# A change to a kernel

A Trainium2 kernel in Tile. Each change is traced through the code before it is run; then its result is given, and at the end why.

## The kernel

This version passes the check below.

~~~python
from contextlib import ExitStack
import concourse.bass as bass
import concourse.tile as tile
from concourse import mybir
from concourse._compat import with_exitstack
from concourse.masks import make_identity
FP = mybir.dt.float32
BF = mybir.dt.bfloat16
HF = mybir.dt.float16
AF = mybir.ActivationFunctionType
OP = mybir.AluOpType
AX = mybir.AxisListType
PSUM = bass.MemoryType.PSUM
P = 128
D = 256
KC = D // P
QB = 4
QW = QB * P
CW = 1024
FAR = -1.0e30
LOWEST = -3.0e38
EPS = 1e-5
@with_exitstack
def kernel_body(
    ctx: ExitStack,
    tc: tile.TileContext,
    x: bass.AP,
    adj: bass.AP,
    adjT: bass.AP,
    w0: bass.AP,
    a0: bass.AP,
    wq1: bass.AP,
    bq1: bass.AP,
    wk1: bass.AP,
    bk1: bass.AP,
    wv1: bass.AP,
    bv1: bass.AP,
    w2: bass.AP,
    a2: bass.AP,
    wq3T: bass.AP,
    wk3T: bass.AP,
    out: bass.AP,
):
    nc = tc.nc
    N = x.shape[0]
    NT = N // P
    NB = N // QW
    NCH = N // CW
    CT = CW // P
    const = ctx.enter_context(tc.tile_pool(name="const", bufs=1))
    feat = ctx.enter_context(tc.tile_pool(name="feat", bufs=1))
    ident = const.tile([P, P], FP, name="ident")
    make_identity(nc, ident)
    eps = const.tile([P, 1], FP, name="eps")
    nc.vector.memset(eps, EPS)
    X = feat.tile([P, NT, D + 1], FP, name="X")
    xv = x.rearrange("(t p) d -> p t d", p=P)
    for b in range(NB):
        nc.sync.dma_start(X[:, b * QB:(b + 1) * QB, :D], xv[:, b * QB:(b + 1) * QB, :])
    nc.vector.memset(X[:, :, D:], 1.0)
    stats = feat.tile([P, NT, 2], FP, name="stats")
    rstd = feat.tile([P, NT], FP, name="rstd")
    def load_w(pool, w, name):
        sb = pool.tile([P, KC, w.shape[1]], FP, name=name)
        nc.scalar.dma_start(sb, w.rearrange("(c p) f -> p c f", p=P))
        return sb
    def spread(pool, ap, dims, shape, name):
        sb = pool.tile(shape, FP, name=name)
        nc.scalar.dma_start(sb, bass.AP(tensor=ap.tensor, offset=ap.offset, ap=[[0, P]] + dims))
        return sb
    def transposed_block(sb, ps, b):
        xT = sb.tile([P, KC, QW], FP, name="xT")
        for c in range(KC):
            pt = ps.tile([P, QB, P], FP, name="px")
            for k in range(QB):
                nc.tensor.transpose(pt[:, k, :], X[:, b * QB + k, c * P:(c + 1) * P], ident)
            if c % 2:
                nc.scalar.copy(xT[:, c, :], pt.rearrange("p k i -> p (k i)"))
            else:
                nc.vector.tensor_copy(xT[:, c, :], pt.rearrange("p k i -> p (k i)"))
        return xT
    def row_stats(sb, y, t):
        st = sb.tile([P, 6], FP, name="bn")
        nc.vector.bn_stats(st, y)
        nc.vector.bn_aggr(stats[:, t, :], st)
    def finish_stats():
        nc.scalar.activation(rstd, stats[:, :, 1], AF.Sqrt, bias=eps)
        nc.vector.reciprocal(rstd, rstd)
    def normalise(y, t):
        nc.vector.tensor_scalar(y, y, stats[:, t, 0:1], rstd[:, t:t + 1], OP.subtract, OP.mult)
    def layernorm():
        finish_stats()
        for t in range(NT):
            normalise(X[:, t, :D], t)
    def weighted_sum(ps, sb, acc, z, V, h, d, H, c, n):
        g = n // P
        for s in range(CW // n):
            pt = ps.tile([P, g, P], FP, name="pz")
            j0 = c * CT + s * g
            for k in range(g):
                nc.tensor.transpose(pt[:, k, :], z[:, (j0 + k) * P:(j0 + k + 1) * P], ident)
            zT = sb.tile([P, g, P], FP, name="zT")
            if (c * (CW // n) + s) % 2:
                nc.scalar.copy(zT, pt)
            else:
                nc.vector.tensor_copy(zT, pt)
            for k in range(g):
                j = j0 + k
                nc.tensor.matmul(acc[:, h * d:(h + 1) * d], zT[:, k, :], V[:, j, h * d:(h + 1) * d],
                                 start=(h == 0 and j == 0), stop=(h == H - 1 and j == NT - 1),
                                 skip_group_check=True)
    def pipelined(units, first, pieces, second, last, lag):
        ready = []
        for u in units:
            first(u)
            for c in range(NCH):
                pieces(u, c)
                ready.append((u, c))
                if len(ready) > lag:
                    second(*ready.pop(0))
            last(u)
        for r in ready:
            second(*r)
    def additive_attention(w, a_src, a_dst, H, slope):
        d = D // H
        with ExitStack() as lay:
            keep = lay.enter_context(tc.tile_pool(name="ga_keep", bufs=1))
            Wh = keep.tile([P, NT, D], FP, name="Wh")
            src = keep.tile([P, NT, H], FP, name="src")
            dst = keep.tile([P, NT, H], FP, name="dst")
            dst_row = keep.tile([P, H, N], FP, name="dst_row")
            with tc.tile_pool(name="ga_w", bufs=1) as wp, \
                 tc.tile_pool(name="ga_in", bufs=2) as sb, \
                 tc.tile_pool(name="ga_ps", bufs=2, space=PSUM) as ps:
                w_sb = load_w(wp, w, "w_sb")
                src_w = spread(wp, *a_src, [P, H, d], "src_w")
                dst_w = spread(wp, *a_dst, [P, H, d], "dst_w")
                for b in range(NB):
                    xT = transposed_block(sb, ps, b)
                    for k in range(QB):
                        t = b * QB + k
                        pw = ps.tile([P, D], FP, name="pw")
                        for c in range(KC):
                            nc.tensor.matmul(pw, xT[:, c, k * P:(k + 1) * P], w_sb[:, c, :],
                                             start=(c == 0), stop=(c == KC - 1))
                        nc.scalar.copy(Wh[:, t, :], pw)
                        wh = Wh[:, t, :].rearrange("p (h d) -> p h d", h=H)
                        for vec, to in ((src_w, src), (dst_w, dst)):
                            prod = sb.tile([P, H, d], FP, name="prod")
                            nc.vector.tensor_tensor(prod, wh, vec, OP.mult)
                            nc.vector.tensor_reduce(to[:, t, :], prod, AX.X, OP.add)
                for h in range(H):
                    for c in range(NCH):
                        pb = ps.tile([P, CT, P], FP, name="pb")
                        for k in range(CT):
                            t = c * CT + k
                            nc.tensor.transpose(pb[:, k, :], dst[:, t, h:h + 1].to_broadcast([P, P]), ident)
                        nc.scalar.copy(dst_row[:, h, c * CW:(c + 1) * CW], pb.rearrange("p k i -> p (k i)"))
            zp = lay.enter_context(tc.tile_pool(name="ga_z", bufs=2))
            sb = lay.enter_context(tc.tile_pool(name="ga_sb", bufs=2))
            ps = lay.enter_context(tc.tile_pool(name="ga_pz", bufs=2, space=PSUM))
            pa = lay.enter_context(tc.tile_pool(name="ga_pa", bufs=2, space=PSUM))
            far, den, acc, z, sh = {}, {}, {}, {}, {}
            def first(u):
                t, h = u
                if h == 0:
                    far[t] = sb.tile([P, N], BF, name="far")
                    nc.gpsimd.dma_start(far[t], adj[t * P:(t + 1) * P, :], max_dma_last_dim=8192)
                    nc.vector.tensor_scalar(far[t], far[t], -1.0, -FAR, OP.add, OP.mult)
                    den[t] = sb.tile([P, H, NCH], FP, name="den")
                z[u] = zp.tile([P, N], FP, name="z")
                top = sb.tile([P, 1], FP, name="top")
                nc.vector.tensor_tensor_reduce(z[u], dst_row[:, h, :], far[t], 1.0, LOWEST,
                                               OP.add, OP.max, top)
                s = src[:, t, h:h + 1]
                e = sb.tile([P, 1], FP, name="e")
                nc.vector.tensor_add(e, top, s)
                m = sb.tile([P, 1], FP, name="m")
                nc.vector.scalar_tensor_tensor(m, e, slope, e, OP.mult, OP.max)
                hi = sb.tile([P, 1], FP, name="hi")
                nc.vector.tensor_sub(hi, s, m)
                lo = sb.tile([P, 1], FP, name="lo")
                nc.vector.scalar_tensor_tensor(lo, s, slope, m, OP.mult, OP.subtract)
                sh[u] = hi, lo
            def scores(u, c):
                hi, lo = sh[u]
                zc = z[u][:, c * CW:(c + 1) * CW]
                low = sb.tile([P, CW], FP, name="low")
                nc.scalar.activation(low, zc, AF.Identity, bias=lo, scale=slope)
                nc.vector.scalar_tensor_tensor(zc, zc, hi, low, OP.add, OP.max)
                nc.scalar.activation(zc, zc, AF.Exp, accum_out=den[u[0]][:, u[1], c:c + 1])
            def sums(u, c):
                t, h = u
                if h == 0 and c == 0:
                    acc[t] = pa.tile([P, D], FP, name="acc")
                weighted_sum(ps, sb, acc[t], z[u], Wh, h, d, H, c, CW)
                if h == H - 1 and c == NCH - 1:
                    rden = sb.tile([P, H], FP, name="rden")
                    nc.vector.tensor_reduce(rden, den[t], AX.X, OP.add)
                    nc.vector.reciprocal(rden, rden)
                    o = sb.tile([P, D], FP, name="o")
                    nc.vector.tensor_tensor(o.rearrange("p (h d) -> p h d", h=H),
                                            acc[t].rearrange("p (h d) -> p h d", h=H),
                                            rden.unsqueeze(2).to_broadcast([P, H, d]), OP.mult)
                    neg = sb.tile([P, D], FP, name="neg")
                    nc.vector.tensor_scalar_min(neg, o, 0.0)
                    nc.scalar.activation(neg, neg, AF.Exp)
                    nc.vector.tensor_scalar_max(o, o, 0.0)
                    nc.vector.scalar_tensor_tensor(o, neg, -1.0, o, OP.add, OP.add)
                    nc.vector.tensor_add(X[:, t, :D], X[:, t, :D], o)
                    row_stats(sb, X[:, t, :D], t)
            pipelined([(t, h) for t in range(NT) for h in range(H)], first, scores, sums, lambda u: None, 2)
            layernorm()
    def multi_head_attention():
        H = 4
        d = D // H
        HP = P // d
        with ExitStack() as lay:
            keep = lay.enter_context(tc.tile_pool(name="mh_keep", bufs=1))
            zp = lay.enter_context(tc.tile_pool(name="mh_z", bufs=3))
            sb = lay.enter_context(tc.tile_pool(name="mh_sb", bufs=2))
            kT = keep.tile([P, KC, N], FP, name="kT")
            V = keep.tile([P, NT, D], FP, name="V")
            wq_sb = load_w(keep, wq1, "wq_sb")
            bq_sb = keep.tile([P, KC], FP, name="bq_sb")
            nc.scalar.dma_start(bq_sb, bq1)
            qscale = d ** -0.5
            nc.vector.tensor_scalar_mul(bq_sb, bq_sb, qscale)
            with tc.tile_pool(name="mh_w", bufs=1) as wp, \
                 tc.tile_pool(name="mh_ps", bufs=2, space=PSUM) as ps:
                wk_sb = load_w(wp, wk1, "wk_sb")
                wv_sb = load_w(wp, wv1, "wv_sb")
                bk_sb = wp.tile([P, KC], FP, name="bk_sb")
                nc.scalar.dma_start(bk_sb, bk1)
                bv_sb = spread(wp, bv1, [[1, D]], [P, D], "bv_sb")
                for b in range(NB):
                    xT = transposed_block(sb, ps, b)
                    for o in range(KC):
                        pk = ps.tile([P, QW], FP, name="pk")
                        for c in range(KC):
                            nc.tensor.matmul(pk, wk_sb[:, c, o * P:(o + 1) * P], xT[:, c, :],
                                             start=(c == 0), stop=(c == KC - 1))
                        nc.scalar.activation(kT[:, o, b * QW:(b + 1) * QW], pk, AF.Identity,
                                             bias=bk_sb[:, o:o + 1])
                    for k in range(QB):
                        pv = ps.tile([P, D], FP, name="pv")
                        for c in range(KC):
                            nc.tensor.matmul(pv, xT[:, c, k * P:(k + 1) * P], wv_sb[:, c, :],
                                             start=(c == 0), stop=(c == KC - 1))
                        nc.vector.tensor_add(V[:, b * QB + k, :], pv, bv_sb)
            pq = lay.enter_context(tc.tile_pool(name="mh_pq", bufs=2, space=PSUM))
            ps = lay.enter_context(tc.tile_pool(name="mh_pz", bufs=2, space=PSUM))
            pa = lay.enter_context(tc.tile_pool(name="mh_pa", bufs=1, space=PSUM))
            px = lay.enter_context(tc.tile_pool(name="mh_px", bufs=1, space=PSUM))
            qT, far, den, acc, z, top = {}, {}, {}, {}, {}, {}
            def first(u):
                t, h = u
                b = t // QB
                if h == 0 and t % QB == 0:
                    xT = transposed_block(sb, px, b)
                    qT[b] = sb.tile([P, KC, QW], FP, name="qT")
                    for o in range(KC):
                        p = px.tile([P, QW], FP, name="px")
                        for c in range(KC):
                            nc.tensor.matmul(p, wq_sb[:, c, o * P:(o + 1) * P], xT[:, c, :],
                                             start=(c == 0), stop=(c == KC - 1))
                        nc.scalar.activation(qT[b][:, o, :], p, AF.Identity,
                                             bias=bq_sb[:, o:o + 1], scale=qscale)
                if h == 0:
                    far[t] = sb.tile([P, N], HF, name="far")
                    nc.gpsimd.dma_start(far[t], adjT[t * P:(t + 1) * P, :], max_dma_last_dim=8192)
                    nc.vector.tensor_scalar(far[t], far[t], -1.0, 10000.0, OP.add, OP.mult)
                    den[t] = sb.tile([P, H], FP, name="den")
                z[u] = zp.tile([P, N], FP, name="z")
                top[u] = sb.tile([P, NCH], FP, name="top")
            def scores(u, c):
                t, h = u
                r = slice((h % HP) * d, (h % HP + 1) * d)
                i = t % QB
                p = pq.tile([P, CW], FP, name="p")
                for s in range(CW // 512):
                    j = c * CW + s * 512
                    nc.tensor.matmul(p[:, s * 512:(s + 1) * 512], qT[t // QB][r, h // HP, i * P:(i + 1) * P],
                                     kT[r, h // HP, j:j + 512], start=True, stop=True)
                nc.vector.tensor_tensor_reduce(z[u][:, c * CW:(c + 1) * CW], p, far[t][:, c * CW:(c + 1) * CW],
                                               1.0, LOWEST, OP.add, OP.max, top[u][:, c:c + 1])
            def exps(u):
                t, h = u
                neg = sb.tile([P, 1], FP, name="neg")
                nc.vector.tensor_reduce(neg, top[u], AX.X, OP.max, negate=True)
                nc.scalar.activation(z[u], z[u], AF.Exp, bias=neg, accum_out=den[t][:, h:h + 1])
            def sums(u, c):
                t, h = u
                if h == 0 and c == 0:
                    acc[t] = pa.tile([P, D], FP, name="acc")
                weighted_sum(ps, sb, acc[t], z[u], V, h, d, H, c, 512)
                if h == H - 1 and c == NCH - 1:
                    rden = sb.tile([P, H], FP, name="rden")
                    nc.vector.reciprocal(rden, den[t])
                    o = sb.tile([P, D], FP, name="o")
                    nc.vector.tensor_tensor(o.rearrange("p (h d) -> p h d", h=H),
                                            acc[t].rearrange("p (h d) -> p h d", h=H),
                                            rden.unsqueeze(2).to_broadcast([P, H, d]), OP.mult)
                    nc.vector.tensor_add(X[:, t, :D], X[:, t, :D], o)
                    row_stats(sb, X[:, t, :D], t)
            pipelined([(t, h) for t in range(NT) for h in range(H)], first, scores, sums, exps, NCH + 1)
            layernorm()
    def cosine_attention():
        MJ = 8
        with ExitStack() as lay:
            keep = lay.enter_context(tc.tile_pool(name="co_keep", bufs=1))
            T = {n: keep.tile([P, N], FP, name=f"{n}T") for n in "qk"}
            Y = keep.tile([P, NT, D], FP, name="Y")
            with tc.tile_pool(name="co_w", bufs=1) as wp, \
                 tc.tile_pool(name="co_in", bufs=2) as sb, \
                 tc.tile_pool(name="co_ps", bufs=2, space=PSUM) as ps:
                w_sb = {"q": load_w(wp, wq3T, "wq3"), "k": load_w(wp, wk3T, "wk3")}
                rows = {n: wp.tile([P, NT, P], FP, name=f"{n}rows") for n in "qk"}
                norm = wp.tile([P, 2, NT], FP, name="norm")
                for b in range(NB):
                    xT = transposed_block(sb, ps, b)
                    for k in range(QB):
                        t = b * QB + k
                        for i, n in enumerate("qk"):
                            pr = ps.tile([P, P], FP, name="pr")
                            for c in range(KC):
                                nc.tensor.matmul(pr, xT[:, c, k * P:(k + 1) * P], w_sb[n][:, c, :],
                                                 start=(c == 0), stop=(c == KC - 1))
                            nc.vector.tensor_copy(rows[n][:, t, :], pr)
                            sq = sb.tile([P, P], FP, name="sq")
                            nc.scalar.activation(sq, pr, AF.Square, accum_out=norm[:, i, t:t + 1])
                nc.scalar.activation(norm, norm, AF.Sqrt)
                nc.vector.tensor_scalar_max(norm, norm, 1e-4)
                nc.vector.reciprocal(norm, norm)
                for i, n in enumerate("qk"):
                    for t in range(NT):
                        nc.vector.tensor_scalar_mul(rows[n][:, t, :], rows[n][:, t, :], norm[:, i, t:t + 1])
                    for b in range(NB):
                        pt = ps.tile([P, QB, P], FP, name="px")
                        for k in range(QB):
                            nc.tensor.transpose(pt[:, k, :], rows[n][:, b * QB + k, :], ident)
                        nc.scalar.copy(T[n][:, b * QW:(b + 1) * QW], pt.rearrange("p k i -> p (k i)"))
            sb = lay.enter_context(tc.tile_pool(name="co_sb", bufs=3))
            ps = lay.enter_context(tc.tile_pool(name="co_pz", bufs=3, space=PSUM))
            pa = lay.enter_context(tc.tile_pool(name="co_pa", bufs=1, space=PSUM))
            edges = adjT.rearrange("(t p) i -> p t i", p=P)
            mask, acc, prob = {}, {}, {}
            def weights(u):
                b, j = u
                cols = slice(b * QW, (b + 1) * QW)
                if j % MJ == 0:
                    mask[b, j // MJ] = sb.tile([P, MJ, QW], BF, name="mask")
                    nc.gpsimd.dma_start(mask[b, j // MJ], edges[:, j:j + MJ, cols])
                p = ps.tile([P, QW], FP, name="p")
                nc.tensor.matmul(p, T["q"][:, j * P:(j + 1) * P], T["k"][:, cols], start=True, stop=True)
                prob[u] = sb.tile([P, QW], FP, name="prob")
                nc.scalar.activation(prob[u], p, AF.Exp)
                nc.vector.tensor_tensor(prob[u], prob[u], mask[b, j // MJ][:, j % MJ, :], OP.mult)
            def sums(u):
                b, j = u
                if j == 0:
                    acc[b] = [pa.tile([P, D + 1], FP, name=f"acc{k}") for k in range(QB)]
                for k in range(QB):
                    nc.tensor.matmul(acc[b][k], prob[u][:, k * P:(k + 1) * P], X[:, j, :],
                                     start=(j == 0), stop=(j == NT - 1))
                if j < NT - 1:
                    return
                for k in range(QB):
                    t = b * QB + k
                    den = acc[b][k][:, D:]
                    some = sb.tile([P, 1], FP, name="some")
                    nc.vector.tensor_scalar(some, den, 0.0, None, OP.is_gt)
                    own = sb.tile([P, 1], FP, name="own")
                    nc.vector.tensor_scalar(own, some, -0.5, 2.0, OP.mult, OP.add)
                    safe = sb.tile([P, 1], FP, name="safe")
                    nc.vector.tensor_scalar(safe, some, -1.0, 1.0, OP.mult, OP.add)
                    nc.vector.tensor_add(safe, safe, den)
                    nc.vector.reciprocal(safe, safe)
                    half = sb.tile([P, 1], FP, name="half")
                    nc.vector.scalar_tensor_tensor(half, safe, 0.5, some, OP.mult, OP.mult)
                    nc.vector.tensor_scalar_mul(Y[:, t, :], X[:, t, :D], own)
                    nc.vector.scalar_tensor_tensor(Y[:, t, :], acc[b][k][:, :D], half, Y[:, t, :],
                                                   OP.mult, OP.add)
                    row_stats(sb, Y[:, t, :], t)
            units = [(b, j) for b in range(NB) for j in range(NT)]
            LAG = 2
            for i in range(len(units) + LAG):
                if i < len(units):
                    weights(units[i])
                if i >= LAG:
                    sums(units[i - LAG])
            finish_stats()
            ov = out.rearrange("(t p) d -> p t d", p=P)
            for b in range(NB):
                for k in range(QB):
                    normalise(Y[:, b * QB + k, :], b * QB + k)
                nc.sync.dma_start(ov[:, b * QB:(b + 1) * QB, :], Y[:, b * QB:(b + 1) * QB, :])
    d0 = a0.shape[1] // 2
    src0 = [[2 * d0, 4], [1, d0]]
    additive_attention(w0, (a0, src0), (a0[:, d0:], src0), 4, 0.2)
    multi_head_attention()
    additive_attention(w2, (a2, [[D, 1], [1, D]]), (a2[D:], [[D, 1], [1, D]]), 1, 0.01)
    cosine_attention()
def kernel(**inputs):
    import numpy as np
    import concourse.bacc as bacc
    from concourse.bass_utils import run_bass_kernel_spmd
    given = {name: np.asarray(a) for name, a in inputs.items()}
    arrays = {
        "x": given["x"],
        "adj": given["adj"],
        "adjT": given["adj"].T,
        "w0": given["L0_gnn_W"],
        "a0": given["L0_gnn_a"],
        "wq1": given["L1_gnn_Wq"],
        "bq1": given["L1_gnn_bq"].reshape(KC, P).T,
        "wk1": given["L1_gnn_Wk"],
        "bk1": given["L1_gnn_bk"].reshape(KC, P).T,
        "wv1": given["L1_gnn_Wv"],
        "bv1": given["L1_gnn_bv"],
        "w2": given["L2_gnn_W"],
        "a2": given["L2_gnn_a"].reshape(2 * D),
        "wq3T": given["L3_gnn_Wq"].T,
        "wk3T": given["L3_gnn_Wk"].T,
    }
    arrays = {f"in_{name}": np.ascontiguousarray(a) for name, a in arrays.items()}
    nc = bacc.Bacc("TRN2", target_bir_lowering=False, num_devices=1)
    args = [nc.dram_tensor(name, a.shape, mybir.dt.from_np(a.dtype), kind="ExternalInput").ap()
            for name, a in arrays.items()]
    out = nc.dram_tensor("out", arrays["in_x"].shape, FP, kind="ExternalOutput").ap()
    with tile.TileContext(nc) as tc:
        kernel_body(tc, *args, out)
    return run_bass_kernel_spmd(nc, [arrays], core_ids=[0]).results[0]["out"]
~~~

## The check

Each version is built for the chip and then run in the instruction-level simulator with its race detector on. The run must end, and the outputs must be finite and agree with the reference within bounds. A version can fail by a data race, a semaphore race, a deadlock, NaN or inf, wrong values, a read of memory that it has not written, or a refusal by the build. The simulator fills memory that was never written with NaN and refuses most reads of bytes that still belong to an earlier tile. Tile gives a tile its slot at its first write; tiles of one tag take their slots in the order in which the code first writes them, while other ready work may be reordered; a deadlock over slots is found when the kernel is built. The race detector takes semaphore waits and drains, with what follows from them, as order. Queue order serves between TensorE's matmuls and transposes, except in the row-tile case below; on another engine it does not order a compute instruction's write after an earlier compute instruction's read, whatever the distance. It also counts as data races, when nothing orders them, two engines on one PSUM bank and 32-partition quadrant, reads included; two matmuls from different row tiles of one tiling mode into one bank and quadrant; and two Pool instructions in which different Q7 cores both read or both write the same 16 partitions, the cores being counted from each operand's start partition. A wait on an engine's compute instruction covers its earlier compute instructions. Most reads of SBUF or PSUM bytes last written under another tensor's name are refused, padding included.

## Change 1, to the kernel above

~~~diff
--- before.py
+++ after.py
@@ -6,7 +6,7 @@
 from concourse.masks import make_identity
 FP = mybir.dt.float32
 BF = mybir.dt.bfloat16
-HF = mybir.dt.float16
+I32 = mybir.dt.int32
 AF = mybir.ActivationFunctionType
 OP = mybir.AluOpType
 AX = mybir.AxisListType
@@ -20,6 +20,7 @@
 FAR = -1.0e30
 LOWEST = -3.0e38
 EPS = 1e-5
+ROOM = 60.0
 @with_exitstack
 def kernel_body(
     ctx: ExitStack,
@@ -214,96 +215,141 @@
     def multi_head_attention():
         H = 4
         d = D // H
-        HP = P // d
+        MJ = 4
         with ExitStack() as lay:
             keep = lay.enter_context(tc.tile_pool(name="mh_keep", bufs=1))
-            zp = lay.enter_context(tc.tile_pool(name="mh_z", bufs=3))
-            sb = lay.enter_context(tc.tile_pool(name="mh_sb", bufs=2))
             kT = keep.tile([P, KC, N], FP, name="kT")
+            qT = keep.tile([P, KC, N], FP, name="qT")
             V = keep.tile([P, NT, D], FP, name="V")
-            wq_sb = load_w(keep, wq1, "wq_sb")
-            bq_sb = keep.tile([P, KC], FP, name="bq_sb")
-            nc.scalar.dma_start(bq_sb, bq1)
+            ones = keep.tile([P, P], FP, name="ones")
+            nc.vector.memset(ones, 1.0)
+            shift = keep.tile([P, 1], FP, name="shift")
             qscale = d ** -0.5
-            nc.vector.tensor_scalar_mul(bq_sb, bq_sb, qscale)
             with tc.tile_pool(name="mh_w", bufs=1) as wp, \
+                 tc.tile_pool(name="mh_in", bufs=2) as sb, \
                  tc.tile_pool(name="mh_ps", bufs=2, space=PSUM) as ps:
-                wk_sb = load_w(wp, wk1, "wk_sb")
-                wv_sb = load_w(wp, wv1, "wv_sb")
-                bk_sb = wp.tile([P, KC], FP, name="bk_sb")
-                nc.scalar.dma_start(bk_sb, bk1)
+                w_sb = {n: load_w(wp, w, f"w{n}_sb") for n, w in (("q", wq1), ("k", wk1), ("v", wv1))}
+                b_sb = {}
+                for n, bias in (("q", bq1), ("k", bk1)):
+                    b_sb[n] = wp.tile([P, KC], FP, name=f"b{n}_sb")
+                    nc.scalar.dma_start(b_sb[n], bias)
+                nc.vector.tensor_scalar_mul(b_sb["q"], b_sb["q"], qscale)
                 bv_sb = spread(wp, bv1, [[1, D]], [P, D], "bv_sb")
+                big = {n: wp.tile([P, NB, KC], FP, name=f"{n}big") for n in "qk"}
                 for b in range(NB):
                     xT = transposed_block(sb, ps, b)
-                    for o in range(KC):
-                        pk = ps.tile([P, QW], FP, name="pk")
-                        for c in range(KC):
-                            nc.tensor.matmul(pk, wk_sb[:, c, o * P:(o + 1) * P], xT[:, c, :],
-                                             start=(c == 0), stop=(c == KC - 1))
-                        nc.scalar.activation(kT[:, o, b * QW:(b + 1) * QW], pk, AF.Identity,
-                                             bias=bk_sb[:, o:o + 1])
+                    for n, to, scale in (("k", kT, 1.0), ("q", qT, qscale)):
+                        for o in range(KC):
+                            pk = ps.tile([P, QW], FP, name="pk")
+                            for c in range(KC):
+                                nc.tensor.matmul(pk, w_sb[n][:, c, o * P:(o + 1) * P], xT[:, c, :],
+                                                 start=(c == 0), stop=(c == KC - 1))
+                            part = to[:, o, b * QW:(b + 1) * QW]
+                            nc.scalar.activation(part, pk, AF.Identity, bias=b_sb[n][:, o:o + 1], scale=scale)
+                            nc.vector.tensor_reduce(big[n][:, b, o:o + 1], part, AX.X, OP.max,
+                                                    apply_absolute_value=True)
                     for k in range(QB):
                         pv = ps.tile([P, D], FP, name="pv")
                         for c in range(KC):
-                            nc.tensor.matmul(pv, xT[:, c, k * P:(k + 1) * P], wv_sb[:, c, :],
+                            nc.tensor.matmul(pv, xT[:, c, k * P:(k + 1) * P], w_sb["v"][:, c, :],
                                              start=(c == 0), stop=(c == KC - 1))
                         nc.vector.tensor_add(V[:, b * QB + k, :], pv, bv_sb)
-            pq = lay.enter_context(tc.tile_pool(name="mh_pq", bufs=2, space=PSUM))
-            ps = lay.enter_context(tc.tile_pool(name="mh_pz", bufs=2, space=PSUM))
+                top = {}
+                for n in "qk":
+                    top[n] = wp.tile([P, KC], FP, name=f"{n}top")
+                    nc.vector.tensor_reduce(top[n], big[n].rearrange("p b o -> p o b"), AX.X, OP.max)
+                nc.vector.tensor_tensor(top["q"], top["q"], top["k"], OP.mult)
+                most = wp.tile([P, KC * KC], FP, name="most")
+                for r in range(KC):
+                    half = slice(r * d, (r + 1) * d)
+                    pm = ps.tile([P, KC], FP, name="pk")
+                    nc.tensor.matmul(pm, ones[half, :], top["q"][half, :], start=True, stop=True)
+                    nc.vector.tensor_copy(most[:, r * KC:(r + 1) * KC], pm)
+                nc.vector.tensor_reduce(shift, most, AX.X, OP.max)
+                nc.vector.tensor_scalar(shift, shift, -1.0, ROOM, OP.mult, OP.add)
+                nc.vector.tensor_scalar_min(shift, shift, 0.0)
+            sb = lay.enter_context(tc.tile_pool(name="mh_sb", bufs=3))
+            mp = lay.enter_context(tc.tile_pool(name="mh_mask", bufs=3))
+            ap = lay.enter_context(tc.tile_pool(name="mh_acc", bufs=1))
+            ps = lay.enter_context(tc.tile_pool(name="mh_pz", bufs=3, space=PSUM))
             pa = lay.enter_context(tc.tile_pool(name="mh_pa", bufs=1, space=PSUM))
-            px = lay.enter_context(tc.tile_pool(name="mh_px", bufs=1, space=PSUM))
-            qT, far, den, acc, z, top = {}, {}, {}, {}, {}, {}
-            def first(u):
-                t, h = u
-                b = t // QB
-                if h == 0 and t % QB == 0:
-                    xT = transposed_block(sb, px, b)
-                    qT[b] = sb.tile([P, KC, QW], FP, name="qT")
-                    for o in range(KC):
-                        p = px.tile([P, QW], FP, name="px")
-                        for c in range(KC):
-                            nc.tensor.matmul(p, wq_sb[:, c, o * P:(o + 1) * P], xT[:, c, :],
-                                             start=(c == 0), stop=(c == KC - 1))
-                        nc.scalar.activation(qT[b][:, o, :], p, AF.Identity,
-                                             bias=bq_sb[:, o:o + 1], scale=qscale)
-                if h == 0:
-                    far[t] = sb.tile([P, N], HF, name="far")
-                    nc.gpsimd.dma_start(far[t], adjT[t * P:(t + 1) * P, :], max_dma_last_dim=8192)
-                    nc.vector.tensor_scalar(far[t], far[t], -1.0, 10000.0, OP.add, OP.mult)
-                    den[t] = sb.tile([P, H], FP, name="den")
-                z[u] = zp.tile([P, N], FP, name="z")
-                top[u] = sb.tile([P, NCH], FP, name="top")
-            def scores(u, c):
-                t, h = u
-                r = slice((h % HP) * d, (h % HP + 1) * d)
-                i = t % QB
-                p = pq.tile([P, CW], FP, name="p")
-                for s in range(CW // 512):
-                    j = c * CW + s * 512
-                    nc.tensor.matmul(p[:, s * 512:(s + 1) * 512], qT[t // QB][r, h // HP, i * P:(i + 1) * P],
-                                     kT[r, h // HP, j:j + 512], start=True, stop=True)
-                nc.vector.tensor_tensor_reduce(z[u][:, c * CW:(c + 1) * CW], p, far[t][:, c * CW:(c + 1) * CW],
-                                               1.0, LOWEST, OP.add, OP.max, top[u][:, c:c + 1])
-            def exps(u):
-                t, h = u
-                neg = sb.tile([P, 1], FP, name="neg")
-                nc.vector.tensor_reduce(neg, top[u], AX.X, OP.max, negate=True)
-                nc.scalar.activation(z[u], z[u], AF.Exp, bias=neg, accum_out=den[t][:, h:h + 1])
-            def sums(u, c):
-                t, h = u
-                if h == 0 and c == 0:
-                    acc[t] = pa.tile([P, D], FP, name="acc")
-                weighted_sum(ps, sb, acc[t], z[u], V, h, d, H, c, 512)
-                if h == H - 1 and c == NCH - 1:
-                    rden = sb.tile([P, H], FP, name="rden")
-                    nc.vector.reciprocal(rden, den[t])
-                    o = sb.tile([P, D], FP, name="o")
-                    nc.vector.tensor_tensor(o.rearrange("p (h d) -> p h d", h=H),
-                                            acc[t].rearrange("p (h d) -> p h d", h=H),
-                                            rden.unsqueeze(2).to_broadcast([P, H, d]), OP.mult)
-                    nc.vector.tensor_add(X[:, t, :D], X[:, t, :D], o)
-                    row_stats(sb, X[:, t, :D], t)
-            pipelined([(t, h) for t in range(NT) for h in range(H)], first, scores, sums, exps, NCH + 1)
+            edges = adj.rearrange("(t p) i -> p t i", p=P)
+            mask, acc, prob, den = {}, {}, {}, {}
+            def weights(u):
+                b, j = u
+                cols = slice(b * QW, (b + 1) * QW)
+                m = b, j // MJ
+                if j % MJ == 0:
+                    mask[m] = mp.tile([P, MJ, QW], I32, name="mask")
+                    nc.sync.dma_start(mask[m], edges[:, j:j + MJ, cols])
+                if j == 0:
+                    den[b] = ap.tile([P, 3, KC * QW], FP, name="den")
+                for c in range(KC):
+                    p = ps.tile([P, KC, QW], FP, name="p")
+                    for r in range(KC):
+                        half = slice(r * d, (r + 1) * d)
+                        nc.tensor.matmul(p[:, r, :], kT[half, c, j * P:(j + 1) * P], qT[half, c, cols],
+                                         start=True, stop=True)
+                    nc.scalar.activation(p, p, AF.Exp, bias=shift)
+                    z = prob[b, j, c] = sb.tile([P, KC, QW], FP, name="prob")
+                    nc.vector.tensor_tensor(z, p, mask[m][:, j % MJ, :].unsqueeze(1).to_broadcast([P, KC, QW]),
+                                            OP.mult)
+                    part, eng = (0, nc.gpsimd) if c == 0 else (2, nc.gpsimd) if j % 4 == 3 else (1, nc.vector)
+                    to = den[b][:, part, :]
+                    flat = z.rearrange("p r i -> p (r i)")
+                    if j == 0 or (part == 2 and j == 3):
+                        eng.tensor_copy(to, flat)
+                    else:
+                        eng.tensor_tensor(to, to, flat, OP.add)
+            def sums(u):
+                b, j = u
+                if j == 0:
+                    acc[b] = pa.tile([P, KC, QW], FP, name="acc")
+                for c in range(KC):
+                    for r in range(KC):
+                        h = KC * c + r
+                        nc.tensor.matmul(acc[b][r * d:(r + 1) * d, c, :], V[:, j, h * d:(h + 1) * d],
+                                         prob[b, j, c][:, r, :], start=(j == 0), stop=(j == NT - 1))
+                if j == NT - 1:
+                    s = acc[b, "sb"] = ap.tile([P, KC, QW], FP, name="accS")
+                    nc.scalar.copy(s[:, 0, :], acc[b][:, 0, :])
+                    nc.vector.tensor_copy(s[:, 1, :], acc[b][:, 1, :])
+            def outputs(b):
+                s = acc[b, "sb"]
+                pd = ps.tile([P, QB, H], FP, name="p")
+                for k in range(QB):
+                    for h in range(H):
+                        lo = (h % KC) * QW + k * P
+                        parts = (0,) if h < KC else (1, 2)
+                        for n in parts:
+                            nc.tensor.matmul(pd[:, k, h:h + 1], den[b][:, n, lo:lo + P], ones[:, 0:1],
+                                             start=(n == parts[0]), stop=(n == parts[-1]))
+                rden = ap.tile([P, QB, H], FP, name="rden")
+                nc.vector.reciprocal(rden, pd)
+                po = ps.tile([P, QB, D], FP, name="p")
+                for k in range(QB):
+                    for c in range(KC):
+                        nc.tensor.transpose(po[:, k, c * P:(c + 1) * P], s[:, c, k * P:(k + 1) * P], ident)
+                o = ap.tile([P, QB, D], FP, name="o")
+                nc.vector.tensor_tensor(o.rearrange("p k (h d) -> p (k h) d", h=H),
+                                        po.rearrange("p k (h d) -> p (k h) d", h=H),
+                                        rden.rearrange("p k h -> p (k h)").unsqueeze(2).to_broadcast([P, QB * H, d]),
+                                        OP.mult)
+                y = X[:, b * QB:(b + 1) * QB, :D]
+                nc.vector.tensor_tensor(y, y, o, OP.add)
+                for k in range(QB):
+                    row_stats(sb, X[:, b * QB + k, :D], b * QB + k)
+            units = [(b, j) for b in range(NB) for j in range(NT)]
+            LAG = 1
+            for i in range(len(units) + LAG):
+                if i < len(units):
+                    weights(units[i])
+                if i >= LAG:
+                    u = units[i - LAG]
+                    sums(u)
+                    if u[1] == 1 and u[0]:
+                        outputs(u[0] - 1)
+            outputs(NB - 1)
             layernorm()
     def cosine_attention():
         MJ = 8
~~~

### Trace

**Step 1. Hunks, in order.**
- Constants: `HF` goes, `I32` comes, `ROOM = 60.0` is added.
- `mh_keep`: `qT` [P,KC,N], `ones`, `shift` are added; `wq_sb`, `bq_sb` move out; `HP` becomes `MJ = 4`; pools `mh_z` and the early `mh_sb` go.
- Projection block: pools `mh_w`, `mh_in`, `mh_ps`; q and k share tag `pk`; `big` collects absolute maxima.
- Shift: `top`, `most`, `pm` (tag `pk`), `shift`.
- Main pools: `mh_sb` 3, `mh_mask` 3, `mh_acc` 1, `mh_pz` 3 (PSUM), `mh_pa` 1 (PSUM).
- `weights`: tags `mask`, `den`, `p`, `prob`. `sums`: tags `acc`, `accS`. `outputs`: two more tiles of tag `p`, plus `rden` and `o`.
- Driver: `LAG = 1`, with `outputs(u[0] - 1)` when `u[1] == 1 and u[0]`.

**Step 2. PSUM space.** In the projection, `px`, `pk`, `pv` take one bank each, times 2, which is 6 banks. In the main part `p` is 2·512·4 = 4096 bytes, 2 banks, times 3 = 6. `acc` is 4096 bytes, 2 banks. The total is 8 of 8. `pd` (64 bytes) and `po` (4·256·4 = 4096) fit in a `p` slot.

**Step 3. SBUF space.** N is not printed. With N = 4096 as a trial: X 32.9 KB, kT, qT and V 32 KB each, prob 12 KB, mask 24 KB, den 12 KB, accS 4 KB, o 4 KB. That is about 186 KB, well under 208 KB. A smaller N is easier.

**Step 4. Head layout.** d = 64. Head h = KC·c + r lies in chunk c, partitions r·64 to r·64+63. `kT[half, c, ...]` and `qT[half, c, cols]` both start on partition 0 or 64. The output is [key, query]. The old mask was `adjT[i, j]` = adj[j, i]; `edges` now comes from `adj` with key rows, which is adj[j, i] too. Orientation agrees.

**Step 5. Do row tiles meet in one bank?** r = 0 writes `p[:, 0, :]`, bytes 0–2047; r = 1 writes `p[:, 1, :]`, the next bank. They are separate banks. The two `pm` tiles are separate tiles, and two live tiles never share a bank.

**Step 6. Accumulation groups in `acc`.** The output is `acc[b][r * d:(r + 1) * d, c, :]`. For c = 0, r = 0 starts in quadrants 0–1 and r = 1 in quadrants 2–3 of the same bank. The Trainium skill's PSUM page has `first_mm` clear the bank only in the quadrants written, and calls groups in different quadrants independent. The two are column tiles with full K = 128. In `pd`, each group is finished before the next starts, so a cleared bit costs nothing.

**Step 7. Operands.** The GpSimd adds use `den` and `prob`, both in SBUF. The VectorE product has one PSUM input, `p`, and an SBUF mask. The `Exp` writes fp32 to PSUM. The mask goes over `nc.sync` into I32; this needs `adj` to be int32, since a cast needs GpSimd. The dtype is not printed, so it stays an open, modest risk.

**Step 8. First writes of `den` parts.** j = 0: part 0 copied by GpSimd, part 1 copied by VectorE. j = 1, 2: adds into 0 and 1. j = 3: part 0 add, part 2 copied by GpSimd. All three parts are written before `outputs` reads them.

**Step 9. Numbers.** The shift is min(0, 60 − bound), so exp stays at or below about e^60. A bound far above 147 could underflow a row, and a query with no edge gives den 0 and then inf. The printed lines do not show either input.

**Step 10. Slot lifetimes across blocks: which tile is held past its successor's first write?** `acc` is copied in `sums(b, NT-1)`, before `sums(b+1, 0)`. `accS` of b−1 is read in `outputs(b-1)`, before `sums(b, NT-1)`. `den` has one slot (`mh_acc`, bufs=1). Its successor is written in `weights((b, 0))`. The readers of the old one are the `pd` matmuls in `outputs(b-1)`. Calls around b = 1:
- weights(1,0); sums(0,NT−1)
- weights(1,1); sums(1,0)
- weights(1,2); sums(1,1); outputs(0)

So `den[1]` is first written in code before `den[0]` is last read. Only reordering could save it: the `pd` matmuls would have to run ahead.

**Step 11. Can the `pd` matmuls run ahead?** Their inputs `den[0]` and `ones` are ready after block 0. But `pd = ps.tile([P, QB, H], FP, name="p")` belongs to tag `p`, whose tiles are first written in code order. Before it come p(1,0,c), p(1,1,c) and p(1,2,c) for c = 0, 1. With three slots, `pd` needs one of p(1,1,1), p(1,2,0), p(1,2,1) released.
- A `p` tile is released only after the product into its `prob` tile. These three feed prob(1,1,1) or later ones, and `prob` first writes also keep code order.
- `prob` has three slots. Once block 0's are gone they hold prob(1,0,0), prob(1,0,1), prob(1,1,0). prob(1,1,1) needs one of those released.
- Each of the three has a reader in the running sum: (1,0,0) `eng.tensor_copy(to, flat)` on GpSimd, (1,0,1) the copy on VectorE, (1,1,0) the add. All write `den[1]`.
- `den[1]` needs the single slot of `den[0]`, which waits for the `pd` matmuls.

The chain closes: pd → p slot → prob(1,1,1) → prob slot → copy into den[1] → den slot → pd. `sums(1,0)` can run, since it needs only `prob(1,0,*)`, but it does not free those tiles alone.

**Step 12. Does the second block exist?** The kernel's chunks are CW = 1024 wide and NCH = N // CW must be at least 1, so NB is at least 2. `outputs(0)` is called at (1,1) and the cycle arises for any usable N.

**Step 13. Remaining places.** `mask` has three slots of four j each, and every reader is inside `weights`, so it closes. `rden` and `o` are used only within one `outputs`.

**Step 14. Weighing.** The slot cycle holds on every schedule that keeps the tag orders, and shows when the kernel is built, before any value is computed. The open questions on the dtype of `adj`, the empty column and the underflow are only possible. The forecast is a deadlock over the `den`, `prob` and `p` slots at the start of the second query block.

Verdict before the run: it deadlocks (chance of passing: 4 in 100).

### Result

The version deadlocked.

~~~text
DeadlockException: Deadlock detected!
Tile mask_15858 (needed by I-15859, InstDMACopy from kernel.py::284) is waiting for a slot of tag 'mask' (without tag= or offset=, a tile's tag is its name) of pool 'mh_mask' (bufs=3); all of that tag's slots are held by mask_15580, mask_15710, mask_15784.
Tile den_15582 (needed by I-15589, InstTensorCopy from kernel.py::301) is waiting for a slot of tag 'den' (without tag= or offset=, a tile's tag is its name) of pool 'mh_acc' (bufs=1); all of that tag's slots are held by den_14992.
Tile prob_15615 (needed by I-15616, InstTensorTensor from kernel.py::295) is waiting for a slot of tag 'prob' (without tag= or offset=, a tile's tag is its name) of pool 'mh_sb' (bufs=3); all of that tag's slots are held by prob_15587, prob_15594, prob_15608.
Tile p_15641 (needed by I-15642, InstMatmult from kernel.py::325) is waiting for a slot of tag 'p' (without tag= or offset=, a tile's tag is its name) of pool 'mh_pz' (bufs=3); all of that tag's slots are held by p_15611, p_15623, p_15630.
If the tiles on a line above must be live at the same time, raise bufs= for their tag or give some of them another tag.
  line 477, in kernel: with tile.TileContext(nc) as tc:
~~~

## Trying a fix

Steps 10 and 11 found this cycle. den_15582 wants the only slot, held by den_14992; prob_15615 and p_15641 (`pd`, line 325) are its other links, and mask_15858 merely queues behind. `den` needs a second slot, which leaves the call order of `outputs` untouched.

~~~diff
--- before.py
+++ after.py
@@ -272,4 +272,5 @@
             mp = lay.enter_context(tc.tile_pool(name="mh_mask", bufs=3))
             ap = lay.enter_context(tc.tile_pool(name="mh_acc", bufs=1))
+            dp = lay.enter_context(tc.tile_pool(name="mh_den", bufs=2))
             ps = lay.enter_context(tc.tile_pool(name="mh_pz", bufs=3, space=PSUM))
             pa = lay.enter_context(tc.tile_pool(name="mh_pa", bufs=1, space=PSUM))
@@ -284,5 +285,5 @@
                     nc.sync.dma_start(mask[m], edges[:, j:j + MJ, cols])
                 if j == 0:
-                    den[b] = ap.tile([P, 3, KC * QW], FP, name="den")
+                    den[b] = dp.tile([P, 3, KC * QW], FP, name="den")
                 for c in range(KC):
                     p = ps.tile([P, KC, QW], FP, name="p")
~~~

Block 1 can start its sums in the second `den` slot, so `prob` and `p` slots turn over and `pd` gets one; block 2 comes long after `outputs(0)`. The extra slot costs 12 KiB, about 198 KiB in all at N = 4096, below the 208 KiB usable. `accS` and `acc` keep one slot safely. What remains is values: the bounded shift could underflow, and the accumulation groups in `acc` have not yet been run. Chance of passing: 84 in 100.

The patched version passed the check.

The run confirms that the two-slot `mh_den` pool cures the fault, and that the shift, the `acc` groups and the SBUF total pass for this check; nothing was run on a chip. No added wait orders the blocks: the patch gives up 12 KiB per partition and keeps the late call of `outputs`. `accS` and `rden` need no such mend. The total of about 198 KiB rests on the trace's trial value of N, which is not printed.

## Why change 1 failed

The rule that decides the case is given with the check: tiles of one tag are first written in the order in which the code writes them. `pd` shares tag `p` with the score tiles of the next block, so it cannot go ahead of them.

Before the change, `den` came from `mh_sb` with `bufs=2`, and `nc.vector.reciprocal(rden, den[t])` read it without any PSUM slot.

On a chip. The build stops while the instructions are being ordered, so no program exists and nothing reaches a chip.

The trace in hindsight. Steps 10 and 11 decided it: the call order around `outputs(0)`, then the chain of slots. Step 12 rightly gets at least two blocks from `CW = 1024` and `QW` = 512. Recounting gives 6 projection banks, 8 of 8 main banks, and the `den` parts first written at j = 0 and j = 3.

Step 13 rightly clears `mask` as a cause.

Steps 3, 7 and 9 leaned on unprinted N, dtype and inputs. The patched version keeps the `nc.sync` mask load, the shift and the unguarded reciprocal, so those doubts did not come true for the tested inputs.

To carry over. When a software-pipelined loop postpones the last read of a tile past its successor's first write, with no spare slot of its tag for that successor, and that read first needs a slot of a tag shared with the loop, follow each holder of the shared tags to what releases it. If all slots of the read's tag are held by tiles that stand before its own and every holder waits, directly or through another shared tag, for a write to the postponed tile's successor, the build deadlocks; a holder that can be released without that write gives its slot to the next unwritten tile of its tag in code order, so the read runs only if free slots and such releases suffice for every tile that stands before its own and for its own.
